# A change to a kernel

A Trainium2 kernel in raw Bass. Each change is traced through the code before it is run; then its result is given, and at the end why.

## The inputs

From the reference program:

~~~python
kernel_name = 'mk_recurrent_d1_jaxref_r4_9e49bf'
~~~

The reference program's inputs, by name, type and shape:

~~~text
L0_attn_hidden_states: float32 [4, 512, 512]
L0_attn_slope_rate: float32 [16, 1, 1]
L0_attn_w_qkv: float32 [6144, 512]
L0_attn_w_gate: float32 [2048, 512]
L0_attn_w_out: float32 [512, 2048]
L0_attn_norm_w: float32 [2048]
L0_ffn_router_weight: float32 [64, 512]
L0_ffn_router_bias: float32 [64]
L0_ffn_expert_bias: float32 [64, 512]
~~~

## The kernel

This version passes the check below. Parts that the changes do not touch are left out, as marked.

~~~python
from contextlib import ExitStack
import numpy as np
import concourse.bass as bass
from concourse import mybir
ALU = mybir.AluOpType
ACT = mybir.ActivationFunctionType
F32 = mybir.dt.float32
F32R = mybir.dt.float32r
AX = mybir.AxisListType.X
P = 128
B, N, H = 4, 512, 512
NH, HD = 16, 128
KT = H // P
PAIRS = NH // 2
# ... lines 15 to 21 stand in the diff
RMS_EPS = 1e-6
QK0, VV, QK1, GG, OO = range(5)
QK = (QK0, QK1)
ORDER = (1, 5, 6, 2, 7, 3, 4)
# ... lines 26 to 30 left out
class Lane:
    def __init__(self, sem):
        self.sem, self.count, self.queue, self.known = sem, 0, [], {}
    def wait_list(self, after):
        need = {}
        for ev in after:
            lane, v, _ = ev
            if self.known.get(lane, 0) >= v:
                continue
            if any(o is not ev and o[2].get(lane, 0) >= v and (o[0], o[1]) != (lane, v) for o in after):
                continue
            need[lane] = max(need.get(lane, 0), v)
        for lane, v, known in after:
            for k, kv in known.items():
                if self.known.get(k, 0) < kv:
                    self.known[k] = kv
            if self.known.get(lane, 0) < v:
                self.known[lane] = v
        return [(lane.sem, v) for lane, v in need.items()]
    def do(self, make, *after, mark=True):
        self.queue.append((self.wait_list([a for a in after if a]), make, (self.sem, 1) if mark else None))
        if not mark:
            return None
        self.count += 1
        known = dict(self.known)
        known[self] = self.count
        return (self, self.count, known)
    def dma(self, port, out, in_, *after):
        def make(eng):
            return eng.dma_start(out, in_)
        self.queue.append((self.wait_list([a for a in after if a]), make, (port.sem, 16)))
        port.count += 16
        known = dict(self.known)
        known[port] = port.count
        return (port, port.count, known)
# ... lines 66 to 75 left out
class Ring:
    def __init__(self, n):
        self.free = [(i, ()) for i in range(n)]
    def take(self):
        return self.free.pop(0)
    def give(self, i, *evs):
# ... lines 82 to 87 stand in the diff
        def sb(name, shape, dt=F32):
            return ctx.enter_context(nc.sbuf_tensor(name, shape, dt))
        def sem(name):
            return ctx.enter_context(nc.semaphore(name))
        xh, xl = sb("xh", [P, 7, 2, N], F32R), sb("xl", [P, 7, 2, N], F32R)
        gh, gl = sb("gh", [P, 7, 256], F32R), sb("gl", [P, 7, 256], F32R)
        wvh, wvl = sb("wvh", [P, 6, 256], F32R), sb("wvl", [P, 6, 256], F32R)
        woh, wol = sb("woh", [P, 1024], F32R), sb("wol", [P, 1024], F32R)
        qh, ql = sb("qh", [P, N], F32R), sb("ql", [P, N], F32R)
        kh, kl = sb("kh", [P, 2, P], F32R), sb("kl", [P, 2, P], F32R)
        vh, vl = sb("vh", [P, 2, P], F32R), sb("vl", [P, 2, P], F32R)
# ... lines 99 to 105 stand in the diff
        qf, kf, vf = sb("qf", [P, 2, N]), sb("kf", [P, 2, N]), sb("vf", [P, 2, 2, 512])
        pf, kt = sb("pf", [P, 2, P]), sb("kt", [P, 2, P])
        raw = sb("raw", [P, 2, 1024])
        wt2 = sb("wt2", [P, 512])
        T = sb("T", [P, NT, N])
        D = sb("D", [P, 2, N])
        sg = sb("sg", [P, 5, N])
        yacc = sb("yacc", [P, 2, 4, H])
        ss = sb("ss", [P, 2, N])
        sq = sb("sq", [P, N])
        xs = sb("xs", [P, NX, H])
# ... lines 117 to 129 left out
        nw = sb("nw", [P, NH])
        rbias = sb("rbias", [P, 1])
        st = sb("st", [P, 4, 6])
        mv = sb("mv", [P, 16, 2])
        ve = sb("ve", [P, 16])
        rstd = sb("rstd", [P, 16])
# ... lines 136 to 144 left out
        psS = ctx.enter_context(nc.psum_tensor("psS", [P, 1536], F32))
        psO = ctx.enter_context(nc.psum_tensor("psO", [P, 512], F32))
        pe, act, dve, pool = (Lane(sem(n)) for n in ("pe_done", "act_done", "dve_done", "pool_done"))
        sp = Lane(None)
        xs_port = [Port(sem(f"xs{i}")) for i in range(NX)]
        raw_port = [Port(sem(f"raw{i}")) for i in range(2)]
        d_port = [Port(sem(f"d{i}")) for i in range(2)]
        y_port = [[Port(sem(f"y{i}_{t}")) for t in range(4)] for i in range(2)]
        dscr_port = Port(sem("dscr_w"))
        def once(name, dst, src, *after):
            return sp.dma(Port(sem(name)), dst, src, *after)
        ring = Ring(3)
# ... lines 157 to 163 stand in the diff
        def mm(o, l, r, start, stop, shared=False):
            return lambda e: e.matmul(o, l, r, start=start, stop=stop, skip_group_check=shared)
        def group(o, ops, after, start=True, shared=False):
            for i, (l, r) in enumerate(ops):
                ev = pe.do(mm(o, l, r, start and i == 0, i == len(ops) - 1, shared), *(after if i == 0 else ()),
                           mark=i == len(ops) - 1)
            return ev
        ln_ev, held = {}, {}
# ... lines 172 to 179 stand in the diff
            ln_ev[tt] = pool.do(lambda g: g.tensor_tensor(rstd[:, tt:tt + 1], ve[:, tt:tt + 1], mhalf[:, 0:1],
# ... lines 181 to 187 stand in the diff
            bank, free = ring.take()
            n = len(sources)
            for k, (src, after) in enumerate(sources):
# ... lines 191 to 195 left out
            lo = dve.do(lambda v: v.tensor_sub(xl[:, blk, :, tk], src, f32(xh[:, blk, :, tk])), hi)
            ring.give(bank, lo)
            xr[(grp, t)] = lo
            return ev
        def halves(ap, half):
            return [ap[:, half * 256 + k * P:half * 256 + (k + 1) * P] for k in range(2)]
        mixed = {}
# ... lines 203 to 209 stand in the diff
            e2 = pool.do(lambda g: g.tensor_sub(c1[:, hi], xb[:, hi], c1[:, lo]), e1)
# ... lines 211 to 226 stand in the diff
            return [xr[(blk // 2, t)] for t in tiles]
        steady = [p for v in range(1, 7) for p in ((GG, v), (QK0, v), (VV, v), (QK1, v), (OO, v))]
        first = [(VV, 0), (QK0, 0), (GG, 0), (QK1, 0), (OO, 0)]
        sequence = []
        for r in range(2):
            sequence += [(p, v + 8 * r) for p, v in first + steady]
            sequence += [(p, 7 + 8 * r) for p in (GG, QK0, VV, QK1, OO)]
        to_load, loaded = list(sequence), {}
        def load_piece():
            if to_load:
                piece, v = to_load.pop(0)
                i, free = rring.take()
                loaded[(piece, v)] = i, sp.dma(raw_port[i], raw[:, i, :], w[v % 8, piece], *free)
# ... lines 240 to 244 left out
        def weights(piece, v):
            i, ld = loaded[(piece, v)]
            a11, a12, a21, a22 = (raw[:, i, k * 256:(k + 1) * 256] for k in range(4))
            s1, s2 = wt2[:, 0:256], wt2[:, 256:512]
            def sums():
                e1 = pool.do(lambda g: g.tensor_add(s1, a21, a22), ld, *wt2_free[0])
# ... lines 251 to 253 left out
            def first_block():
                return split(gh[:, 0, :], gl[:, 0, :], a11, ld, g_used.get(0))
            yield
            e2, e3 = sums()
            g_ready[0] = lo = first_block()
            yield
            wl = split(gh[:, 1:3, :], gl[:, 1:3, :], wt2[:, :].rearrange("p (b c) -> p b c", b=2), e2, g_used.get(1))
            g_ready[1] = wl
            e4 = pool.do(lambda g: g.tensor_sub(a11, a12, s2), lo, e3)
            wt2_free[0] = (e4, wl)
            yield
            g_ready[2] = split(gh[:, 3:5, :], gl[:, 3:5, :], raw[:, i, 256:768].rearrange("p (b c) -> p b c", b=2),
                               e3, g_used.get(2))
            yield
            src = raw[:, i, :].rearrange("p (b c) -> p b c", b=4)[:, 0:4:3, :]
            g_ready[3] = lo = split(gh[:, 5:7, :], gl[:, 5:7, :], src, e4, g_used.get(3))
            rring.give(i, lo)
            load_piece()
            yield
        v_ready, v_used, o_ready, o_used = [()], [None], [None], [None]
        def value_weights(v):
            i, ld = loaded[(VV, v)]
            total = pool.do(lambda g: g.tensor_add(wt2[:, :], raw[:, i, 0:512], raw[:, i, 512:1024]), ld, *wt2_free[0])
            out_ = []
            for c in range(2):
                src = raw[:, i, c * 512:c * 512 + 512].rearrange("p (b c) -> p b c", b=2)
                out_.append(split(wvh[:, 2 * c:2 * c + 2, :], wvl[:, 2 * c:2 * c + 2, :], src, ld, v_used[0]))
            src = wt2[:, :].rearrange("p (b c) -> p b c", b=2)
            out_.append(split(wvh[:, 4:6, :], wvl[:, 4:6, :], src, total, v_used[0]))
            wt2_free[0] = (out_[2],)
            rring.give(i, out_[1], total)
            load_piece()
            v_ready[0] = tuple(out_)
        def out_weights(v):
            i, ld = loaded[(OO, v)]
            for c in range(2):
                cs = slice(c * 512, c * 512 + 512)
                lo = split(woh[:, cs], wol[:, cs], raw[:, i, cs], ld, o_used[0])
            rring.give(i, lo)
            load_piece()
            o_ready[0] = lo
        d_ready, d_used = {}, {}
        dtab_ev = {}
        def spread_decay(p0, p1):
            n = 2 * (p1 - p0)
            port = Port(sem(f"dtab{p0}"))
            for o, (off, step) in enumerate(((P, -1), (P + 1, 0))):
                src = bass.AP(tensor=dscr.tensor, offset=2 * p0 * ROW + off, ap=[[ROW, n], [step, P], [1, C]])
                ev = sp.dma(port, dtab[2 * p0:2 * p1, :, o * C:o * C + C], src, *dscr_ev)
            for p in range(p0, p1):
                dtab_ev[p] = ev
        def load_decay(k):
            if k < 32:
                h = k % 16
                d_ready[k] = sp.dma(d_port[k % 2], D[:, k % 2, :], dtab[h], *d_used.get(k - 2, ()), dtab_ev[h // 2])
# ... lines 309 to 333 left out
        def seven(kind, nx):
            s = {}
            def p1():
                s["a"], free = ring.take()
                a = psR[:, s["a"], :]
                ev = product(1, a, True, free)
                s["seed"] = act_copy(psB[:, :], a, ev, *b_free[0])
            def p5():
                s["e"], free = ring.take()
                e = psR[:, s["e"], :]
                ev = product(5, e, True, free)
                s["t5"], free = tring.take()
                s["s5"] = act_copy(T[:, s["t5"], :], e, ev, *free)
            def p6():
                ev = product(6, psB[:, :], False, (s["seed"],))
                e, s5 = psR[:, s["e"], :], T[:, s["t5"], :]
                s["u2"] = dve.do(lambda v: v.tensor_add(e, psB[:, :], s5), ev, s["s5"])
                next(nx, None)
            def p2():
                a = psR[:, s["a"], :]
                ev = product(2, a, False, (s["seed"],))
                ring.give(s["a"], take_result(kind, 0, a, ev))
                next(nx, None)
            def p7():
                ev = product(7, psB[:, :], False, (s["u2"],))
                t, free = tring.take()
                s5 = T[:, s["t5"], :]
                s["c22"] = dve.do(lambda v: v.tensor_add(T[:, t, :], psB[:, :], s5), ev, *free)
                tring.give(s["t5"], s["c22"])
                tring.give(t, take_result(kind, 3, T[:, t, :], s["c22"]))
            def p3():
                e = psR[:, s["e"], :]
                ev = product(3, e, False, (s["u2"],))
                ring.give(s["e"], take_result(kind, 1, e, ev))
                next(nx, None)
            def p4():
                ev = product(4, psB[:, :], False, (s["c22"],))
                b_free[0] = (take_result(kind, 2, psB[:, :], ev),)
                next(nx, None)
            return p1, p5, p6, p2, p7, p3, p4
        PAIRED = ([(0, 0, 0), (0, 1, 1), (1, 0, 2), (1, 1, 3)], [(2, 0, 4), (2, 1, 5), (3, 0, 0), (3, 1, 1)])
        def half_values(j, c):
# ... lines 376 to 388 left out
        def values(j):
            half_values(j, 0)
            half_values(j, 1)
# ... lines 392 to 394 left out
        def split_keys(j):
            keys = kf[:, j, :].rearrange("p (c t) -> p c t", c=2)[:, :, 0:P]
            ready["kl"] = split(kh[:, :, :], kl[:, :, :], keys, ready[("k", j)], split_free[0])
        def split_queries(j):
            ready["ql"] = split(qh[:, :], ql[:, :], qf[:, j, :], ready[("q", j)], split_free[0])
        def split_values(hh, j):
            src = vf[:, j, :, hh * P:hh * P + P]
            ready["vl"] = split(vh[:, :, :], vl[:, :, :], src, ready[("v", j, 0)], ready[("v", j, 1)], vsplit_free[0])
# ... lines 403 to 417 left out
        def decayed(k, j, evs):
# ... lines 419 to 424 left out
            t, free = tring.take()
# ... lines 426 to 434 left out
            t2, free = tring.take()
# ... lines 436 to 438 left out
            lo = dve.do(lambda v: v.tensor_sub(pl[:, :, :], dst, f32(ph[:, :, :])), hi)
            tring.give(t, lo)
            hi = act.do(lambda a: a.activation(dh[:, :], T[:, t2, 0:C], ACT.Copy), q)
            q = dve.do(lambda v: v.tensor_sub(dl[:, :], T[:, t2, 0:C], f32(dh[:, :])), hi)
            tring.give(t2, q)
            return {"wide": lo, "last": f, "key": key, "query": q}
        def state(hh, j, done):
            o = psS[:, 1280:1408]
            ops = [(kt[:, k, :], vf[:, j, 0, k * 256 + hh * P:k * 256 + hh * P + P]) for k in range(2)]
            ev = group(o, ops, (done["key"], ready[("v", j, 0)]))
            hi = act.do(lambda a: a.activation(kvh[:, :], o, ACT.Copy), ev)
            done["state"] = lo = dve.do(lambda v: v.tensor_sub(kvl[:, :], o, f32(kvh[:, :])), hi)
            kt_free[0] = (lo,)
        o_free, sg_of, ss_ev = [()], {}, {}
        def mix(hh, j, done):
            for c in range(2):
                qs = slice(c * C, c * C + C)
                ops = [(vh[:, c, :], ph[:, c, :]), (vl[:, c, :], ph[:, c, :]), (vh[:, c, :], pl[:, c, :])]
                for i, (l, r) in enumerate(ops):
# ... lines 458 to 460 left out
                pe.do(mm(psO[:, c * C + P:c * C + C], vf[:, j, c, 256 + hh * P:256 + hh * P + P], pf[:, c, :],
                         False, c == 0), done["last"], mark=False)
            ops = [(kvh[:, :], dh[:, :]), (kvl[:, :], dh[:, :]), (kvh[:, :], dl[:, :])]
            for i, (l, r) in enumerate(ops):
# ... lines 465 to 469 left out
        z_of = {}
        def gated(hh, j, head, ev, start, last=False):
            t, free = tring.take()
            k, sg_ready = sg_of[(hh, j)].pop(0)
            z = dve.do(lambda v: v.scalar_tensor_tensor(T[:, t, :], sg[:, k, :], 1.0, psO[:, :], ALU.add, ALU.mult),
                       ev, sg_ready, *free)
            sring.give(k, z)
            i, zfree = zring.take()
            half = nw[:, head:head + 1]
            hi = act.do(lambda a: a.activation(zh[:, i, :], T[:, t, :], ACT.Copy, scale=half), z, nw_ev, *zfree)
            q = act.do(lambda a: a.activation(sq[:, :], psO[:, :], ACT.Square), z, sq_free[0])
            o_free[0] = (z, q)
# ... lines 482 to 488 stand in the diff
                lane = dve if last else pool
# ... lines 490 to 496 stand in the diff
                           *((ss_ev[j], ones_ev) + o_free[0] if t == 0 else ()), mark=t == 3)
            ss_ev[j] = ev
            e = dve.do(lambda v: v.tensor_scalar(vo[:, j, :], psO[:, 0:4], 1.0 / (NH * HD), RMS_EPS,
                                                 ALU.mult, ALU.add), ev)
            o_free[0] = (e,)
            rms_ev[j] = pool.do(lambda g: g.tensor_tensor(ro[:, j, :], vo[:, j, :], mhalf[:, :], ALU.pow),
                                e, mhalf_ev)
        def out_tile(dst, t, zs, hs, start, after):
            tk = slice(t * P, (t + 1) * P)
            for n, (i, lo) in zip(hs, zs):
                wo = slice(n * 512, n * 512 + 512)
                ops = [(zh[:, i, tk], woh[:, wo]), (zh[:, i, tk], wol[:, wo]), (zl[:, i, tk], woh[:, wo])]
                ev = group(dst, ops, (lo, o_ready[0]) + after, start and n == hs[0], True)
# ... lines 510 to 516 stand in the diff
                ev = out_tile(src, t, zs, (0, 1), True, tuple(free))
                if start:
                    e = dve.do(lambda v: v.tensor_copy(acc, src), ev, y_ev.get((j, t)))
                else:
                    e = dve.do(lambda v: v.tensor_add(acc, src, acc), ev, y_ev.get((j, t)))
                ring.give(bank, e)
                y_ev[(j, t)] = e
                return ev
            ev = [one(t) for t in range(4)][-1]
            for i, _ in zs:
                zring.give(i, ev)
        def fetch(tt):
            rows = slice(tt * P, (tt + 1) * P)
            i, ldx = load_x(tt)
            j, free = xring.take()
            ldg = sp.dma(xs_port[j], xs[:, j, :], gscr[rows, :], g_ev[tt], *free)
            held[tt] = i, j, ldx, ldg
        def finish_tile(j, tt):
            t = tt % 4
            acc = yacc[:, j, t, :]
            a, b, ldx, ldg = held.pop(tt)
            e = dve.do(lambda v: v.scalar_tensor_tensor(acc, acc, ro[:, j, t:t + 1], xs[:, b, :], ALU.mult, ALU.mult),
                       y_ev[(j, t)], rms_ev[j], ldg)
            e = dve.do(lambda v: v.tensor_add(acc, acc, xs[:, a, :]), e, ldx)
            xring.give(a, e)
            xring.give(b, e)
            y_ev[(j, t)] = sp.dma(y_port[j][t], out[tt * P:(tt + 1) * P, :], acc, e)
        lg_ev, ex_ev, g_ev, rt = {}, {}, {}, {}
        def router_logits(j):
            bank, free = ring.take()
            ops = [(rhl[:, i, :], xh[:, b, k, :]) for b, k, i in PAIRED[j]]
            ops += [(rhl[:, i, :], xl[:, b, k, :]) for b, k, i in PAIRED[j]]
            ev = group(psR[:, bank, :], ops, (*tokens(2 * j), r_ready) + tuple(free))
            x_used[0] = ev
            t, tfree = xring.take()
            e = act.do(lambda a: a.activation(xs[:, t, :], psR[:, bank, :], ACT.Identity, bias=rbias[:, :]),
                       ev, rbias_ev, *tfree)
            ring.give(bank, e)
            rt["logits"] = t, e
        def router_shift(b):
            t, e = rt["logits"]
            bank2, free = ring.take()
            for k in range(4):
                ev = pe.do(lambda p, k=k: p.transpose(psR[:, bank2, k * P:(k + 1) * P], xs[:, t, k * P:(k + 1) * P],
                                                      ident[:, :]), *((e, *free) if k == 0 else ()), mark=k == 3)
            xring.give(t, ev)
            src = psR[:, bank2, :].rearrange("p (t e) -> p t e", t=4)
            e = act.do(lambda a: a.activation(en[:, :, :], src[:, :, E:2 * E], ACT.Copy), ev, rt.get("en_free"))
            e = dve.do(lambda v: v.tensor_add(lg[:, :, :], src[:, :, 0:E], en[:, :, :]), e, rt.get("top_done"))
            ring.give(bank2, e)
            e = dve.do(lambda v: v.tensor_reduce(mx[:, :], lg[:, :, :], AX, ALU.max), e, rt.get("mx"))
# ... lines 568 to 572 left out
        def router_exp(b):
            prev = rt.get("top_done")
            e1 = act.do(lambda a: a.activation(ex[:, :, :], lg[:, :, :], ACT.Silu), lg_ev[b], prev)
            e2 = act.do(lambda a: a.activation(en[:, :, :], lg[:, :, :], ACT.Silu, scale=-1.0), lg_ev[b], prev)
            e = dve.do(lambda v: v.reciprocal(en[:, :, :], en[:, :, :]), e2)
            ex_ev[b] = rt["en_free"] = e = dve.do(lambda v: v.scalar_tensor_tensor(ex[:, :, :], ex[:, :, :], -1.0, en[:, :, :],
                                                                                   ALU.mult, ALU.mult), e, e1)
            e = dve.do(lambda v: v.tensor_reduce(es[:, :], ex[:, :, :], AX, ALU.add), e, prev)
            rt["sums"] = dve.do(lambda v: v.reciprocal(ra[:, 4 * b:4 * b + 4, 1], es[:, :]), e)
        def router_top(tt):
            b, k = divmod(tt, 4)
            prev = rt.get("top_done")
            e = dve.do(lambda v: v.max(top[:, :], lg[:, k, :]), ex_ev[b], prev)
            e = dve.do(lambda v: v.match_replace(rest[:, :], top[:, :], lg[:, k, :], TAKEN), e)
            wv = dve.do(lambda v: v.scalar_tensor_tensor(wt[:, :], rest[:, :], TAKEN / 2, ex[:, k, :],
                                                         ALU.is_lt, ALU.mult), e)
            hi = act.do(lambda a: a.activation(whl[:, 0:E], wt[:, :], ACT.Copy), wv, rt.get("whl_free"))
            e = dve.do(lambda v: v.tensor_reduce(s8[:, :], wt[:, :], AX, ALU.add), wv)
            e = dve.do(lambda v: v.tensor_mul(ra[:, tt, 0:1], s8[:, :], ra[:, tt, 1:2]), e, rt["sums"])
            lo = dve.do(lambda v: v.tensor_sub(whl[:, E:2 * E], wt[:, :], f32(whl[:, 0:E])), hi)
            rt["top_done"] = rt["whl"] = lo
        def router_turn(tt):
            bank, free = ring.take()
            ev = pe.do(lambda p: p.transpose(psR[:, bank, 0:P], f32(whl[:, :]), ident[:, :]), rt["whl"], *free)
            rt["whl_free"] = ev
            e = act.do(lambda a: a.activation(wT[:, :], psR[:, bank, 0:P], ACT.Copy), ev, rt.get("wT_free"))
            ring.give(bank, e)
            rt["wT"] = e
        def router_out(tt):
            i, ld = held.pop(tt)
# ... lines 603 to 609 stand in the diff
                                                        ALU.mult, ALU.add), e, ev)
            ring.give(bank, e)
            e = act.do(lambda a: a.activation(xs[:, i, :], T[:, t, :], ACT.Silu), e)
            tring.give(t, e)
            g_ev[tt] = sp.dma(xs_port[i], gscr[tt * P:(tt + 1) * P, :], xs[:, i, :], e)
            xring.give(i, g_ev[tt])
        r_ready = e_ready = None
        def load_router():
            i, free = xring.take()
            held["r"] = i, sp.dma(xs_port[i], xs[:, i, 0:KT * E], rw, *free)
            j, free = xring.take()
            ld = sp.dma(xs_port[j], xs[0:E, j, :], eb, *free)
            held["e"] = j, sp.dma(xs_port[j], xs[E:P, j, :], eb, ld)
        def split_router():
            nonlocal r_ready, e_ready
            i, ld = held.pop("r")
            n = KT * E
            total = pool.do(lambda g: g.tensor_add(xs[:, i, n:n + 2 * E], xs[:, i, 0:2 * E], xs[:, i, 2 * E:n]), ld)
            src = xs[:, i, 0:n + 2 * E].rearrange("p (k e) -> p k e", e=E)
            hi = act.do(lambda a: a.activation(rhl[:, :, 0:E], src, ACT.Copy), total)
            r_ready = dve.do(lambda v: v.tensor_sub(rhl[:, :, E:2 * E], src, f32(rhl[:, :, 0:E])), hi)
            xring.give(i, r_ready)
            j, ld = held.pop("e")
            e_ready = split(eh[:, :], el[:, :], xs[:, j, :], ld)
            xring.give(j, e_ready)
        mhalf_ev = pool.do(lambda g: g.memset(mhalf[:, :], -0.5))
        ebase_ev = pool.do(lambda g: g.memset(ebase[:, :], float(np.e)))
        ones_ev = pool.do(lambda g: g.memset(ones[:, :], 1.0))
# ... lines 638 to 655 stand in the diff
        for i in range(WARM):
# ... lines 657 to 684 stand in the diff
            sp.dma(dscr_port, bass.AP(tensor=dscr.tensor, offset=0, ap=[[ROW, NH], [1, P]]), dzero[:, :], z_ev),
# ... lines 686 to 739 stand in the diff
            k = 2 * v + hh
            unit[(v, i)] = decayed(k, j, scores(j))
            if j == 1:
                load_decay(k + 2)
        def do_state(v, i):
            state(*divmod(i, 2), unit[(v, i)])
        def do_mix(v, i, last=False):
            hh, j = divmod(i, 2)
            ev = mix(hh, j, unit.pop((v, i)))
            gated(hh, j, 2 * (v % 8) + hh, ev, v % 8 == 0 and hh == 0, last)
        def do_out(v, j):
# ... lines 751 to 869 stand in the diff
            do_state(v, 1)
            p6()
            do_mix(v, 1)
            split_values(1, 0)
            do_scores(v, 2)
            split_keys(1)
            split_queries(1)
            p2()
            p7()
            do_state(v, 2)
            p3()
            do_mix(v, 2)
# ... lines 882 to 892 stand in the diff
        assert not pend, pend
        ends = [y_ev[(y, t)] for y in range(2) for t in range(4)]
        with nc.Block() as block:
            @block.tensor
            def _(e):
                pe.play(e)
            @block.scalar
            def _(e):
                act.play(e)
            @block.vector
            def _(e):
                dve.play(e)
            @block.gpsimd
            def _(e):
                pool.play(e)
            @block.sync
            def _(e):
                sp.play(e)
                for port in xs_port + [dscr_port]:
                    e.wait_ge(port.sem, port.count)
                for lane, v, _ in ends:
                    e.wait_ge(lane.sem, v)
def kernel(L0_attn_hidden_states, L0_attn_slope_rate, L0_attn_w_qkv, L0_attn_w_gate, L0_attn_w_out, L0_attn_norm_w,
# ... lines 916 to 920 left out
    wq = as_np(L0_attn_w_qkv).reshape(PAIRS, 2, 3, HD, KT, P)
    wg = as_np(L0_attn_w_gate).reshape(PAIRS, 2, HD, KT, P)
    wo = as_np(L0_attn_w_out).reshape(H, PAIRS, 2, HD)
    w = np.empty((PAIRS, 5, P, 1024), wq.dtype)
    for i, piece in enumerate(QK):
        w[:, piece, :, 0:512] = wq[:, i, 1].transpose(0, 3, 2, 1).reshape(PAIRS, P, 512)
        w[:, piece, :, 512:1024] = wq[:, i, 0].transpose(0, 3, 2, 1).reshape(PAIRS, P, 512)
    w[:, VV] = wq[:, :, 2].transpose(0, 4, 3, 1, 2).reshape(PAIRS, P, 1024)
    w[:, GG] = wg.transpose(0, 4, 1, 3, 2).reshape(PAIRS, P, 1024)
    w[:, OO] = wo.transpose(1, 3, 2, 0).reshape(PAIRS, P, 1024)
    arrays = {
        "x": as_np(L0_attn_hidden_states).reshape(B * N, H),
# ... lines 933 to 942 left out
    args = {n: nc.dram_tensor(n, a.shape, mybir.dt.from_np(a.dtype), kind="ExternalInput").ap()
            for n, a in arrays.items()}
    out = nc.dram_tensor("out_0_dram", (B * N, H), F32, kind="ExternalOutput").ap()
    build(nc, **args, out=out)
    r = _run(nc, [arrays], core_ids=[0])
    return r.results[0]["out_0_dram"].reshape(B, N, H)
~~~

## The check

Each version is built for the chip and then run in the instruction-level simulator with its race detector on. The run must end, and the outputs must be finite and agree with the reference within bounds. A version can fail by a data race, a semaphore race, a deadlock, NaN or inf, wrong values, a read of memory that it has not written, or a refusal by the build. The simulator fills memory that was never written with NaN and refuses most reads of bytes that still belong to an earlier tile.

## Change 1, to the kernel above

~~~diff
--- before.py
+++ after.py
@@ -15,7 +15,7 @@
 E = 64
 TOP = 8
 NX = 6
-NT = 7
+NT = 5
 TAKEN = -3e38
 WARM = 3
 LN_EPS = 1e-5
@@ -82,6 +82,7 @@
         self.free.append((i, evs))
 def build(nc, x, w, slope, norm_w, rw, rb, eb, ident_in, steps_in, out):
     gscr = nc.dram_tensor("gscr", (B * N, H), F32, kind="Internal").ap()
+    xnorm = nc.dram_tensor("xnorm", (B * N, H), F32, kind="Internal").ap()
     dscr = nc.dram_tensor("dscr", (NH, ROW), F32, kind="Internal").ap()
     dtab = nc.dram_tensor("dtab", (NH, P, N), F32, kind="Internal").ap()
     with ExitStack() as ctx:
@@ -99,7 +100,7 @@
         ph, pl = sb("ph", [P, 2, C], F32R), sb("pl", [P, 2, C], F32R)
         dh, dl = sb("dh", [P, C], F32R), sb("dl", [P, C], F32R)
         kvh, kvl = sb("kvh", [P, P], F32R), sb("kvl", [P, P], F32R)
-        zh, zl = sb("zh", [P, 3, N], F32R), sb("zl", [P, 3, N], F32R)
+        zh, zl = sb("zh", [P, 4, N], F32R), sb("zl", [P, 4, N], F32R)
         rhl = sb("rhl", [P, 6, 2 * E], F32R)
         eh, el = sb("eh", [P, H], F32R), sb("el", [P, H], F32R)
         whl, wT = sb("whl", [P, 2 * E], F32R), sb("wT", [P, P], F32R)
@@ -157,7 +158,7 @@
         tring = Ring(NT)
         xring = Ring(NX)
         rring = Ring(2)
-        zring = Ring(3)
+        zring = Ring(4)
         sring = Ring(5)
         def f32(ap):
             return ap.bitcast(F32)
@@ -172,8 +173,18 @@
         def load_x(tt):
             i, free = xring.take()
             return i, sp.dma(xs_port[i], xs[:, i, :], x[tt * P:(tt + 1) * P, :], *free)
+        xn_ev, y_ev = {}, {}
+        def row(i):
+            return xs[:, i, :] if i < NX else yacc[:, 0, i - NX, :]
+        def load_early(t):
+            return NX + t, sp.dma(y_port[0][t], yacc[:, 0, t, :], x[t * P:(t + 1) * P, :])
+        def load_rows(tt):
+            if tt < 8:
+                return load_x(tt)
+            i, free = xring.take()
+            return i, sp.dma(xs_port[i], xs[:, i, :], xnorm[tt * P:(tt + 1) * P, :], xn_ev[tt], *free)
         def stat(tt, i, ld):
-            e = dve.do(lambda v: v.bn_stats(st[:, tt % 4, :], xs[:, i, :]), ld)
+            e = dve.do(lambda v: v.bn_stats(st[:, tt % 4, :], row(i)), ld)
             done = e
             e = dve.do(lambda v: v.bn_aggr(mv[:, tt, :], st[:, tt % 4, :]), e)
             e = dve.do(lambda v: v.tensor_scalar(ve[:, tt:tt + 1], mv[:, tt, 1:2], LN_EPS, None, ALU.add), e)
@@ -181,7 +192,7 @@
                                                           ALU.pow), e, mhalf_ev)
             return done
         def normalise(tt, i, ld):
-            return dve.do(lambda v: v.tensor_scalar(xs[:, i, :], xs[:, i, :], mv[:, tt, 0:1], rstd[:, tt:tt + 1],
+            return dve.do(lambda v: v.tensor_scalar(row(i), row(i), mv[:, tt, 0:1], rstd[:, tt:tt + 1],
                                                     ALU.subtract, ALU.mult), ld, ln_ev[tt])
         xr, x_used = {}, [None]
         def place(t, grp, sources):
@@ -203,7 +214,7 @@
         def combine(t, a, na, b, nb):
             i, ifree = xring.take()
             j, jfree = xring.take()
-            xa, xb, c1, c2 = xs[:, a, :], xs[:, b, :], xs[:, i, :], xs[:, j, :]
+            xa, xb, c1, c2 = row(a), row(b), row(i), row(j)
             lo, hi = slice(0, 256), slice(256, 512)
             e1 = pool.do(lambda g: g.tensor_sub(c1[:, lo], xb[:, lo], xa[:, lo]), na, nb, *ifree)
             e3 = pool.do(lambda g: g.tensor_sub(c2[:, lo], xb[:, lo], xb[:, hi]), nb, *jfree)
@@ -211,16 +222,19 @@
             e4 = pool.do(lambda g: g.tensor_sub(c2[:, hi], xa[:, hi], c1[:, hi]), e2)
             mixed[t] = i, j, e2, e3, e4
         def tile_a(t, a, na):
-            xa = xs[:, a, :]
+            xa = row(a)
             place(t, 0, [(s, na) for s in halves(xa, 0) + halves(xa, 1)])
         def tile_b(t, a, b, nb):
             i, j, e2, e3, e4 = mixed.pop(t)
-            xb, c1, c2 = xs[:, b, :], xs[:, i, :], xs[:, j, :]
+            xb, c1, c2 = row(b), row(i), row(j)
             ev = place(t, 1, [(s, nb) for s in halves(xb, 1)] + [(s, e3) for s in halves(c2, 0)])
-            xring.give(a, ev, e4)
+            if a < NX:
+                xring.give(a, ev, e4)
+            else:
+                y_ev[(0, a - NX)] = e4
             xring.give(b, ev, e4)
             ev = place(t, 2, [(s, e2) for s in halves(c1, 0) + halves(c1, 1)])
-            xring.give(i, ev)
+            xring.give(i, ev, e4)
             ev = place(t, 3, [(s, e4) for s in halves(c2, 1)])
             xring.give(j, ev)
         def tokens(blk, tiles=range(4)):
@@ -482,7 +496,7 @@
             lo = dve.do(lambda v: v.scalar_tensor_tensor(zl[:, i, :], T[:, t, :], half, f32(zh[:, i, :]),
                                                          ALU.mult, ALU.subtract), hi)
             tring.give(t, lo)
-            z_of[(hh, j)] = i, lo
+            z_of.setdefault((hh, j), []).append((i, lo))
             if start:
                 a = pool.do(lambda g: g.tensor_copy(ss[:, j, :], sq[:, :]), q, ss_ev.get(j))
             else:
@@ -490,7 +504,7 @@
                 a = lane.do(lambda g: g.tensor_add(ss[:, j, :], ss[:, j, :], sq[:, :]), q, ss_ev.get(j))
             ss_ev[j] = a
             sq_free[0] = a
-        y_ev, rms_ev = {}, {}
+        rms_ev = {}
         def rms(j):
             for t in range(4):
                 ev = pe.do(mm(psO[:, t:t + 1], ss[:, j, t * P:(t + 1) * P], ones[:, :], True, True),
@@ -510,7 +524,7 @@
             o_used[0] = ev
             return ev
         def project_out(j, start):
-            zs = z_of.pop((0, j)), z_of.pop((1, j))
+            zs = z_of[(0, j)].pop(0), z_of[(1, j)].pop(0)
             def one(t):
                 bank, free = ring.take()
                 src, acc = psR[:, bank, :], yacc[:, j, t, :]
@@ -603,7 +617,7 @@
             bank, free = ring.take()
             ev = group(psR[:, bank, :], [(wT[:, :], eh[:, :]), (wT[:, :], el[:, :])], (rt["wT"], e_ready, *free))
             rt["wT_free"] = ev
-            nx = normalise(tt, i, ld)
+            nx = normalise(tt, i, ld) if tt < 8 else ld
             t, tfree = tring.take()
             e = dve.do(lambda v: v.tensor_scalar(T[:, t, :], xs[:, i, :], ra[:, tt, 0:1], None, ALU.mult), nx, *tfree)
             e = dve.do(lambda v: v.scalar_tensor_tensor(T[:, t, :], psR[:, bank, :], ra[:, tt, 1:2], T[:, t, :],
@@ -638,18 +652,14 @@
         rzero_ev = pool.do(lambda g: g.memset(rbias[:, :], 0.0))
         z_ev = pool.do(lambda g: g.memset(dzero[:, :], 0.0))
         act.do(lambda a: a.activation(es[:, 0:1], ones[:, :], ACT.Silu), ones_ev)
-        xrows = {}
-        def load_rows(r, t):
-            xrows[t] = load_x(8 * r + t), load_x(8 * r + 4 + t)
-        load_rows(0, 0)
+        rows_of = {t: load_early(t) for t in range(4)}
         ident_ev = once("ident_in", ident[:, :], ident_in)
         load_piece()
-        load_rows(0, 1)
         load_piece()
+        rows_of.update({t: load_x(t) for t in (4, 5)})
         sl_ev = once("slope_in", sl[:, :], bass.AP(tensor=slope.tensor, offset=0, ap=[[1, NH], [0, 8], [1, 1]]))
         dexp_ev = once("steps_in", dexp[:, :], steps_in)
         nw_ev = once("nw_in", nw[:, :], norm_w)
-        nw_ev = pool.do(lambda g: g.tensor_scalar(nw[:, :], nw[:, :], 0.5, None, ALU.mult), nw_ev)
         rbias_ev = once("rb_in", rbias[0:E, :], rb, rzero_ev)
         idle, _ = tring.take()
         e = dve.do(lambda v: v.memset(T[:, idle, :], 0.0))
@@ -657,28 +667,63 @@
             ev = pe.do(mm(psB[:, :], T[:, idle, 0:P], T[:, idle, :], True, True), e)
         tring.give(idle, ev)
         b_free[0] = (ev,)
-        def prepare(r, t, fresh):
-            (a, lda), (b, ldb) = xrows.pop(t)
-            ta, tb = 8 * r + t, 8 * r + 4 + t
-            if fresh:
-                stat(ta, a, lda)
-                stat(tb, b, ldb)
-            na, nb = normalise(ta, a, lda), normalise(tb, b, ldb)
-            combine(t, a, na, b, nb)
-            tile_a(t, a, na)
-            return a, b, nb
-        def all_steps(prep):
-            for _ in prep:
-                pass
+        PLACES = 7
+        pend = {}
+        def later(v, place_, fn):
+            pend.setdefault((v, place_), []).append(fn)
+        def hook(v, place_):
+            for fn in pend.pop((v, place_), ()):
+                fn()
+        def step(at, n=1):
+            k = at[0] * PLACES + at[1] + n
+            return divmod(k, PLACES)
+        def router(r, j, at):
+            b = 2 * r + j
+            later(*at, lambda: router_logits(j))
+            at = step(at)
+            later(*at, lambda: router_shift(b))
+            at = step(at)
+            later(*at, lambda: router_exp(b))
+            for t in range(4):
+                tt = 4 * b + t
+                later(*step(at, -1), lambda tt=tt: held.__setitem__(tt, load_rows(tt)))
+                at = step(at)
+                later(*at, lambda tt=tt: router_top(tt))
+                at = step(at)
+                later(*at, lambda tt=tt: router_turn(tt))
+                at = step(at)
+                later(*at, lambda tt=tt: router_out(tt))
+            return at
+        later(0, 0, load_router)
+        later(0, 4, split_router)
+        for r in range(2):
+            at = router(r, 0, (1 + 8 * r, 0))
+            at = router(r, 1, step(at, 2))
+        for k, tt in enumerate(range(8, 16)):
+            def load(tt=tt):
+                held[tt] = load_x(tt)
+            def keep(tt=tt):
+                i, ld = held.pop(tt)
+                stat(tt, i, ld)
+                e = normalise(tt, i, ld)
+                xn_ev[tt] = sp.dma(xs_port[i], xnorm[tt * P:(tt + 1) * P, :], xs[:, i, :], e)
+                xring.give(i, xn_ev[tt])
+            later(*step((5, 6), k), load)
+            later(*step((5, 6), k + 2), keep)
+        for k in range(4):
+            for tt in (2 * k, 2 * k + 1):
+                later(8, k, lambda tt=tt: fetch(tt))
+                later(8, k + 1, lambda tt=tt: finish_tile(tt // 4, tt))
+        norm = {}
+        def normal(tt):
+            i, ld = rows_of[tt]
+            stat(tt, i, ld)
+            norm[tt] = normalise(tt, i, ld)
         for t in range(4):
-            a, b, nb = prepare(0, t, True)
-            if t == 0:
+            normal(t)
+            tile_a(t, rows_of[t][0], norm[t])
+            if t == 1:
                 value_weights(0)
-            if t == 1:
-                all_steps(weights(QK0, 0))
-            tile_b(t, a, b, nb)
-            if t + 2 < 4:
-                load_rows(0, t + 2)
         e = pool.do(lambda g: g.tensor_scalar(dexp[:, :], dexp[:, :], sl[:, :], None, ALU.mult), sl_ev, dexp_ev)
         dval_ev = pool.do(lambda g: g.tensor_tensor(dval[:, :], ebase[:, :], dexp[:, :], ALU.pow), e, ebase_ev)
         dscr_ev = (
@@ -686,54 +731,7 @@
             sp.dma(dscr_port, bass.AP(tensor=dscr.tensor, offset=P, ap=[[ROW, NH], [PART, 8], [1, PART]]), dval[:, :],
                    dval_ev),
         )
-        spread_decay(0, 1)
-        load_decay(0)
-        load_decay(1)
-        spread_decay(1, PAIRS)
-        pend = {}
-        def later(v, place_, fn):
-            pend.setdefault((v, place_), []).append(fn)
-        def hook(v, place_):
-            for fn in pend.pop((v, place_), ()):
-                fn()
-        def next_place(v, n):
-            return (v, n + 1) if n < 6 else (v + 1, 0)
-        def router(r, j, at):
-            b = 2 * r + j
-            later(*at, lambda: router_logits(j))
-            at = next_place(*at)
-            later(*at, lambda: router_shift(b))
-            at = next_place(*at)
-            later(*at, lambda: router_exp(b))
-            for t in range(4):
-                tt = 4 * b + t
-                at = next_place(*at)
-                later(*at, lambda tt=tt: (held.__setitem__(tt, load_x(tt)), router_top(tt)))
-                at = next_place(*at)
-                later(*at, lambda tt=tt: router_turn(tt))
-                at = next_place(*at)
-                later(*at, lambda tt=tt: router_out(tt))
-            return at
-        later(0, 0, load_router)
-        later(0, 3, split_router)
-        for r in range(2):
-            at = router(r, 0, (1 + 8 * r, 0))
-            at = router(r, 1, next_place(*at))
-        at = (5, 3)
-        for t in range(8):
-            tt = 8 + t
-            def moments(tt=tt):
-                i, ld = held.pop(tt)
-                xring.give(i, stat(tt, i, ld))
-            later(*at, lambda tt=tt: held.__setitem__(tt, load_x(tt)))
-            at = next_place(*at)
-            later(*at, moments)
-        for k, (f, e) in enumerate(((2, 3), (3, 4), (4, 5), (5, 6))):
-            for tt in (2 * k, 2 * k + 1):
-                later(8, e, lambda tt=tt: finish_tile(tt // 4, tt))
-        for k, f in enumerate((2, 3, 4, 5)):
-            for tt in (2 * k, 2 * k + 1):
-                later(8, f, lambda tt=tt: fetch(tt))
+        nw_ev = pool.do(lambda g: g.tensor_scalar(nw[:, :], nw[:, :], 0.5, None, ALU.mult), nw_ev)
         unit = {}
         def do_scores(v, i):
             hh, j = divmod(i, 2)
@@ -751,119 +749,46 @@
             project_out(j, v % 8 == 0)
             if v % 8 == 7:
                 rms(j)
-        preps = {}
         def prep(kind, v):
             g = weights(kind, v)
             next(g)
             return g
-        for v in range(16):
-            r, p = divmod(v, 8)
-            opening, closing = p == 0, p == 7
-            if opening:
-                values(0)
-                values(1)
-                if v:
-                    do_out(v - 1, 1)
-                    hook(v, 1)
-            nx = prep(GG if opening else QK1, v)
+        def keys(v, nx):
             p1, p5, p6, p2, p7, p3, p4 = seven(QK0, nx)
             p1()
             p5()
-            if not opening:
+            if v % 8:
                 do_state(v - 1, 3)
             p6()
-            if not opening:
+            if v % 8:
                 do_mix(v - 1, 3)
-                split_values(0, 0)
             p2()
-            if opening:
-                split_values(0, 0)
             p7()
             p3()
             split_keys(0)
             p4()
+            split_queries(0)
             hook(v, 0)
-            split_queries(0)
-            if opening:
-                nx = prep(QK1, v)
-                for step in seven(GG, nx):
-                    step()
-            elif closing:
-                values(1)
-            else:
-                do_out(v - 1, 1)
-                hook(v, 1)
+        def first_scores(v):
             do_scores(v, 0)
-            if not closing:
-                out_weights(v)
             split_keys(1)
             split_queries(1)
-            if not opening:
-                values(0)
-                split_values(0, 0)
-            hook(v, 2)
-            nx = prep(GG, v + 1) if not closing else iter(())
+        def second_keys(v, nx):
             p1, p5, p6, p2, p7, p3, p4 = seven(QK1, nx)
             p1()
             do_state(v, 0)
             p5()
             do_mix(v, 0)
-            split_values(0, 1)
             p6()
             do_scores(v, 1)
             p2()
             p7()
             p3()
             split_keys(0)
-            if closing:
-                do_state(v, 1)
             p4()
             split_queries(0)
-            hook(v, 3)
-            if closing:
-                do_out(v - 1, 1)
-                hook(v, 1)
-                out_weights(v)
-                if v < 15:
-                    load_rows(1, 0)
-                    value_weights(v + 1)
-                    load_rows(1, 1)
-                do_mix(v, 1)
-                split_values(1, 0)
-                do_scores(v, 2)
-                split_keys(1)
-                split_queries(1)
-                if v < 15:
-                    a, b, nb = prepare(1, 0, False)
-                    tile_b(0, a, b, nb)
-                    load_rows(1, 2)
-                do_state(v, 2)
-                do_mix(v, 2)
-                split_values(1, 1)
-                do_scores(v, 3)
-                if v < 15:
-                    a, b, nb = prepare(1, 1, False)
-                    tile_b(1, a, b, nb)
-                    load_rows(1, 3)
-                do_out(v, 0)
-                do_state(v, 3)
-                if v < 15:
-                    all_steps(weights(QK0, v + 1))
-                    a, b, nb = prepare(1, 2, False)
-                    tile_b(2, a, b, nb)
-                do_mix(v, 3, v == 15)
-                if v < 15:
-                    a, b, nb = prepare(1, 3, False)
-                    tile_b(3, a, b, nb)
-                hook(v, 4)
-                hook(v, 5)
-                hook(v, 6)
-                continue
-            if not opening:
-                values(1)
-            split_values(0, 1)
             hook(v, 4)
-            nx = prep(QK0, v + 1)
+        def gates(v, nx):
             p1, p5, p6, p2, p7, p3, p4 = seven(GG, nx)
             p1()
             p5()
@@ -882,11 +807,135 @@
             split_values(1, 1)
             p4()
             do_scores(v, 3)
+            hook(v, 6)
+            value_weights(v + 1)
+        def opening(v):
+            nx = prep(GG, v)
+            keys(v, nx)
+            nx = prep(QK1, v)
+            for p in seven(GG, nx):
+                p()
+            hook(v, 1)
+            first_scores(v)
+            split_values(0, 0)
+            hook(v, 2)
+            hook(v, 3)
+            nx = prep(GG, v + 1)
+            out_weights(v)
+            second_keys(v, nx)
+            split_values(0, 1)
             hook(v, 5)
-            value_weights(v + 1)
+            gates(v, prep(QK0, v + 1))
+        def steady(v):
+            keys(v, prep(QK1, v))
+            do_out(v - 1, 0)
+            hook(v, 1)
+            first_scores(v)
+            do_out(v - 1, 1)
+            hook(v, 2)
+            values(0)
+            split_values(0, 0)
+            out_weights(v)
+            hook(v, 3)
+            second_keys(v, prep(GG, v + 1))
+            values(1)
+            split_values(0, 1)
+            hook(v, 5)
+            gates(v, prep(QK0, v + 1))
+        def closing(v, fill):
+            keys(v, prep(QK1, v))
+            do_out(v - 1, 0)
+            hook(v, 1)
+            first_scores(v)
+            hook(v, 2)
+            values(0)
+            split_values(0, 0)
+            hook(v, 3)
+            second_keys(v, iter(()))
+            values(1)
+            split_values(0, 1)
+            hook(v, 5)
+            next(fill)
+            do_scores(v, 2)
+            split_keys(1)
+            split_queries(1)
+            do_state(v, 1)
+            do_mix(v, 1)
+            split_values(1, 0)
+            next(fill)
+            do_out(v - 1, 1)
+            out_weights(v)
+            do_state(v, 2)
+            do_scores(v, 3)
+            do_mix(v, 2)
+            split_values(1, 1)
+            next(fill)
+            do_state(v, 3)
+            do_mix(v, 3)
+            next(fill)
             do_out(v, 0)
+            next(fill)
+            do_out(v, 1)
+            next(fill)
             hook(v, 6)
-        do_out(15, 1)
+        def second_rows():
+            for t in range(4):
+                rows_of[8 + t] = None
+            pairs = {}
+            def get(t):
+                pairs[t] = load_rows(8 + t), load_rows(12 + t)
+            def put(t):
+                (a, lda), (b, ldb) = pairs.pop(t)
+                combine(t, a, lda, b, ldb)
+                tile_a(t, a, lda)
+                tile_b(t, a, b, ldb)
+            get(0)
+            value_weights(8)
+            yield
+            get(1)
+            put(0)
+            yield
+            all_steps(weights(QK0, 8))
+            get(2)
+            put(1)
+            yield
+            yield
+            get(3)
+            put(2)
+            yield
+            put(3)
+            yield
+        def nothing():
+            while True:
+                yield
+        def all_steps(prep):
+            for _ in prep:
+                pass
+        values(0)
+        for t in range(4):
+            normal(4 + t)
+            combine(t, rows_of[t][0], norm[t], rows_of[4 + t][0], norm[4 + t])
+            tile_b(t, rows_of[t][0], rows_of[4 + t][0], norm[4 + t])
+            if t < 2:
+                rows_of[6 + t] = load_x(6 + t)
+            if t == 1:
+                half_values(1, 0)
+                all_steps(weights(QK0, 0))
+        half_values(1, 1)
+        spread_decay(0, 1)
+        load_decay(0)
+        load_decay(1)
+        spread_decay(1, PAIRS)
+        opening(0)
+        for v in range(1, 7):
+            steady(v)
+        closing(7, second_rows())
+        values(0)
+        values(1)
+        opening(8)
+        for v in range(9, 15):
+            steady(v)
+        closing(15, nothing())
         for tt in range(8, 16):
             fetch(tt)
             finish_tile(tt // 4 % 2, tt)
~~~

### Trace

1. Hunks in order.
- `NT` 7→5: scratch `T`, `tring`.
- `xnorm`: new internal DRAM tensor.
- `zh`, `zl` and `zring` 3→4.
- `load_early`, `row`, `load_rows`: rows 0..3 go into `yacc[:, 0, t]` on `y_port[0][t]`; rows 8..15 come back from `xnorm`.
- `stat`, `normalise`, `combine`, `tile_a`, `tile_b` use `row`; the last sets `y_ev[(0, t)] = e4`, and slot `i` is released with `e4` added.
- `z_of` becomes lists; `project_out` pops the first entry; `router_out` normalises only `tt < 8`.
- The start-up, the hook schedule, and the order of units per head pair `v` are rewritten as `opening`, `steady`, `closing`, `second_rows`.

2. Space. `T` loses 2×2048 bytes per partition; `zh` and `zl` gain 2×2048. The net is 0.

3. Can `xring` (6 slots) run empty at build time? At the start rows 4 and 5 hold 2 and `combine` takes 2 more; `tile_b` returns three slots. The normalising pass loads at place k and keeps at k+2, so it holds at most 3. In `second_rows`, get(0) and get(1) hold 4, put(0) takes 2 to reach 6, and `tile_b` returns 4. At (8,0) two fetches hold 4; at (8,1) the finishes were appended before the next fetches. It never empties.

4. Does `raw` load in the order consumed? The sequence is VV0, QK0, GG0, QK1, OO0, GG1, QK0, VV1, QK1, OO1. Consumption is value_weights(0), QK0, GG in `keys`, QK1 in the gate products, OO, GG1, QK0, VV1. Around v = 7 it is QK1, VV8, OO7, QK0 8, while slots held are (OO7, VV8), then (OO7, QK0 8), then (QK0 8, GG8). Each lookup finds its piece.

5. Rows held in `yacc`. Are they overwritten early? `project_out` at v = 0 writes `acc` with `y_ev.get((j, t))`, which is `e4`, the last Pool reader. The transposes of `tile_a` precede its matmuls on TensorE, and matmuls complete in program order by the Trainium skill's TensorE page. Closed.

6. `xnorm`: the last `keep` is at step((5,6), 9) = (7,1). The first read is in `next(fill)` after hook (7,5), and `load_rows` waits on `xn_ev[tt]`. Closed. Every place 0..6 is hooked in each kind of pass, and the latest entry is (13,2), so `pend` empties.

7. `zring`: in `steady`, mix 3 of v-1 makes 4, and two `do_out` calls return all. In `closing`, `do_out(v-1, 0)` leaves 2, mixes 0 and 1 make 4, and `do_out(v-1, 1)` returns 2 before mix 2. The list pop takes the v-1 entry. `sring` peaks at 5 of 5 in `gates`. `tring` holds `t5` plus the two in `decayed` and at most one or two more, within 5 on the printed lines.

8. Placing the second half over `xh`: could values(1), now after `second_keys` in `closing`, still be reading? `half_values` is partly left out, but the new `xh` is copied from a PSUM bank that later TensorE instructions fill, and TensorE completes in order. Closed.

9. Per-unit buffers. `decayed` writes `ph`, `pl`, `dh`, `dl`, `pf`, and the key event covers `kt`. The declarations `ph [P, 2, C]`, `dh [P, C]` and `kt [P, 2, P]` have no unit index: `mix` reads `ph[:, c, :]` with c the chunk, and `state` reads `kt[:, k, :]` for k = 0, 1. So one unit's tables live at a time. Each `do_scores(v, i+1)` must follow `do_state(v, i)` and `do_mix(v, i)`.
- `second_keys`: `do_state(v, 0)`, `do_mix(v, 0)`, then `do_scores(v, 1)`. In order.
- `gates`: `do_state(v, 1)`, `do_mix(v, 1)`, `do_scores(v, 2)`, then state and mix 2, then `do_scores(v, 3)`. In order.
- `keys` of v+1: state and mix of unit 3 before `first_scores`. In order.
- `closing`: after the first `next(fill)` stand `do_scores(v, 2)`, `split_keys(1)`, `split_queries(1)`, `do_state(v, 1)`, `do_mix(v, 1)`. Later `do_scores(v, 3)` stands before `do_mix(v, 2)`. The removed closing code had `do_mix(v, 1)` before `do_scores(v, 2)`.

10. Does any wait order these at v = 7? Unit (7,2) rewrites `kt`. The release for it is `kt_free[0] = (lo,)`, set in `state`; the latest call is state(7,0), long met. State (7,1) is queued on TensorE after the unit-2 scores and waits on `done["key"]` of unit (7,1) and `ready[("v", j, 0)]`, both older. No printed wait joins that read to unit 2's write of `kt`, in either direction: the write cannot wait for a state not yet queued, and the read waits for an older key. The engines run independently by the Trainium skill's architecture page, so read and write are unordered. The exact writer of `kt` is in left-out lines 419-438; whichever engine it is, TensorE does not write SBUF.

11. Would it be wrong values only? For `pl`, mix(7,1) presumably waits `done["state"]`, a VectorE event queued after unit 2's `tensor_sub(pl...)`; those left-out waits could order the overwrite first, and mix 1 would then take unit 2's scores: deterministic damage. The `kt` accesses have no such link, so the race stands ahead of it, and the race detector meets it during the run. No cycle appears: unit 2's writers wait only on events already queued, so a hang is not forecast.

12. Ranking: the unordered write and read of `kt` in `closing(7)`, with the early overwrite of the score tables behind it as wrong values. Earlier passes v = 0..6 show no fault on the printed lines. The forecast is a data race, with wrong values as the alternative if an unseen wait orders `kt`.

Verdict before the run: it fails with a data race (chance of passing: 5 in 100).

### Result

The version failed with a data race.

~~~text
PsumBankConflict: PSUM bank conflict (core 0): Activation READ(psS) and the earlier PE WRITE(psS) both use PSUM bank 6, partitions 0-31, and nothing orders them: the earlier instruction is PE instruction #2884 and engine Activation is only synchronized with PE instructions through #2874.
Prior Instruction I-3190 :  PE Matmult out=[dt.float32@psS_set+1280:[[1536, 128], [1, 128]]] in=[dt.float32@vf_set+1280:[[2048, 128], [1, 128]], dt.float32@kt_set+128:[[256, 128], [1, 128]]] start_tensor_calc=False stop_tensor_calc=True tile_size=(128, 128) tile_position=(0, 0)  update:S[pe_done]++1
Current Instruction I-7828 : ACT Activation wait:S[d1]>=128 out=[dt.float32@kt_set:[[256, 128], [1, 128]]] in=[dt.float32@psS_set+1024:[[1536, 128], [1, 128]], 0, dt.float32@D_set+767:[[1024, 128], [1, 1]], 0] func=ActivationFunctionType.Copy  update:S[act_done]++1
~~~

## Trying a fix

Steps 9 and 10 found this order fault. PE instruction #2884 is state(7,1), reading kt and writing psS+1280; Activation reads psS+1024 in bank 6 for unit (7,2), synchronized through #2874. State and mix must precede the next scores, for units 1 and 2.

~~~diff
--- before.py
+++ after.py
@@ -857,17 +857,17 @@
             hook(v, 5)
             next(fill)
+            do_state(v, 1)
+            do_mix(v, 1)
+            split_values(1, 0)
             do_scores(v, 2)
             split_keys(1)
             split_queries(1)
-            do_state(v, 1)
-            do_mix(v, 1)
-            split_values(1, 0)
             next(fill)
             do_out(v - 1, 1)
             out_weights(v)
             do_state(v, 2)
-            do_scores(v, 3)
             do_mix(v, 2)
             split_values(1, 1)
+            do_scores(v, 3)
             next(fill)
             do_state(v, 3)
~~~

Each unit's state and mix now precede the next scores, as in gates, so the scores event that Activation waits for lies behind the state matmul on PE. The zring count still peaks at 4, because do_out(v - 1, 1) stays between mix 1 and mix 2. No space is added. The main risk is a second fault from v = 7 onward that the stop hid, such as in placing the second rows; a pass is more likely. Chance of passing: 80 in 100.

The patched version passed the check.

The run confirms the reordering at units 1 and 2 together; the patched version was not run on a chip. The patch cures the fault in both `closing` passes. It gives up queuing the next unit's scores ahead of the pending state or mix there. The move of `do_scores(v, 3)` behind `do_mix(v, 2)` was not tested alone. The forecast that Activation waits for the scores event rests on left-out lines of `decayed`.

## Why change 1 failed

The rule comes from the Trainium skill's PSUM page: two engines must not access one bank and quadrant unordered. Before the change, `closing` queued state and mix 1 first, and the ACT copy into `kvh`, which waits on the state's matmuls, kept Activation's later copy into `kt` behind them.

Results on a chip could be wrong (not run): a collision raises an error and colliding reads mostly get wrong data, and `kt` can be overwritten before the state reads it.

The trace in hindsight. Steps 9 and 10 decided it. The trace named the overlap on `kt`; the message names the PSUM bank shared by that state's matmul and the very Activation that writes `kt`, so the cause is the same. Step 10 left the `kt` writer open; the message shows Activation. Step 11 rested on left-out waits, and its wrong values were not seen in a run. Steps 7 and 8 rest partly on left-out lines.

To carry over. When units sharing single-copy tables and a PSUM bank are reordered, check in every variant of the loop body that each unit's last use of a table or bank is queued before the next unit's conflicting use on another engine, since an event not yet created cannot be waited on.
